# A change to a kernel

A Trainium2 kernel in raw Bass. Each change is traced through the code before it is run; then its result is given, and at the end why.

## The inputs

From the reference program:

~~~python
kernel_name = 'mk_conv_preact_d1_conv_nchw384_624409'
_drawn_inputs = setup_inputs
def setup_inputs(seed: int = 0):
    np.random.seed(seed)
    _w = jnp.asarray
    def _rec_inputs():
        import jax
        import jax.numpy as jnp
        _gk = jax.random.key(seed)
        x = -0.0001476 + 0.9999 * jax.random.normal(jax.random.fold_in(_gk, 1), (32, 384, 56, 56), jnp.float32)
        return x
    x = _rec_inputs()
    def _L0_conv_setup():
        import jax, jax.numpy as jnp
        import numpy as np
        B, C, H, W = (32, 384, 56, 56)
        key = jax.random.key(seed)
        k1, k2, k3 = jax.random.split(key, 3)
        x = jax.random.normal(k1, (B, C, H, W), dtype=jnp.float32)
        weight = jax.random.normal(k2, (C, 1, H, 1), dtype=jnp.float32) * 0.02
        bias = jax.random.normal(k3, (C,), dtype=jnp.float32)
        return {'x': x, 'weight': weight, 'bias': bias}
    _L0_conv_all = _L0_conv_setup()
    _L0_conv_in = {k: v for k, v in _L0_conv_all.items() if k in ('weight', 'bias', )}
    del _L0_conv_all
    return {
        "x": x,
        "L0_conv_weight": _L0_conv_in["weight"],
        "L0_conv_bias": _L0_conv_in["bias"],
    }
def setup_inputs(seed=0):
    import zlib
    import numpy as np
    out = dict(_drawn_inputs(seed))
    spreads = {}
    factors = {}
    for name, (base, spread) in spreads.items():
        noise = np.random.default_rng([zlib.crc32(name.encode()), seed]).standard_normal(out[name].shape)
        drawn = base * np.exp(spread * noise) if base else spread * noise
        out[name] = jnp.asarray(drawn.astype(out[name].dtype))
    for name, factor in factors.items():
        out[name] = (out[name] * factor).astype(out[name].dtype)
    return out
~~~

## The kernel

This version passes the check below.

~~~python
import itertools
from contextlib import ExitStack
import concourse.bass as bass
from concourse import mybir
ALU = mybir.AluOpType
ACT = mybir.ActivationFunctionType
AXIS = mybir.AxisListType
F32 = mybir.dt.float32
B, C, H, W = 32, 384, 56, 56
GROUPS = 32
CG = C // GROUPS
EPS = 1e-5
PAR = 2
P = 128
SIDE = P // PAR
QUARTER = SIDE // 2
LANES = ((4, 5, 6, 3), (0, 1, 2, 3))
SHARED = 3
SPARE_ROWS = ((3, QUARTER), (P - QUARTER + 3, P))
DATA = PAR * H
PIECES = ((0, P, 2, 0), (1, P, 4, 64), (35, 99, 4, 96))
WIDE = (3, P, 4)
WIDE_ROWS = 32
WIDE_SLOTS = (0, 1)
BP = 8
HALVES = 2
CH = CG // HALVES
ROW = CH * W
FREE = BP * ROW
N = BP * W
UNITS = GROUPS * B // (PAR * BP)
PER_GROUP = UNITS // GROUPS
COUNT = CG * H * W
SUBS = HALVES * BP * 2
BLOCK = SIDE * CG
TAPS = PAR * BLOCK
XS = 6
NS = 2
RS = 4
BANKS = 6
KEEP = 4
LEAD_STATS = 3
LEAD_COEF = 2
LEAD_NORM = 1
DVE_CH = (0, 2, 4, 6, 8, 10)
ACT_CH = (1, 3, 5, 7, 9, 11)
def row_of(i):
    q, g, j = i // QUARTER, i % QUARTER // 4, i % 4
    return 8 * LANES[q][j] + g
def is_data(p):
    return not (p % 4 == 3 and any(a <= p < b for a, b in SPARE_ROWS))
def through(channels, u, c):
    return u * len(channels) + sum(k <= c for k in channels)
def build(nc, x, wide, taps, bias, out):
    with ExitStack() as ctx:
        def sb(name, shape):
            return ctx.enter_context(nc.sbuf_tensor(name, shape, F32))
        def psum(name, shape):
            return ctx.enter_context(nc.psum_tensor(name, shape, F32))
        def sem(name):
            return ctx.enter_context(nc.semaphore(name))
        xt = sb("xt", [P, XS, HALVES, FREE])
        xn = sb("xn", [P, NS, HALVES, FREE])
        kept = sb("kept", [P, KEEP, N])
        runs = sb("runs", [P, 2, TAPS])
        bias_all = sb("bias_all", [P, C])
        neg_mean = sb("neg_mean", [P, P])
        avg = sb("avg", [P, P])
        avg_dev = sb("avg_dev", [P, P])
        eps = sb("eps", [P, 1])
        warm = sb("warm", [P, 1])
        three_halves = sb("three_halves", [P, BP])
        st = sb("st", [P, RS, HALVES, BP, 6])
        mpart = sb("mpart", [P, BP, 2])
        msum = sb("msum", [P, RS, BP])
        nmean = sb("nmean", [P, RS, BP])
        dev = sb("dev", [P, RS, SUBS])
        var = sb("var", [P, RS, BP])
        std = sb("std", [P, RS, BP])
        r0 = sb("r0", [P, RS, BP])
        hv = sb("hv", [P, BP])
        newt = sb("newt", [P, BP])
        rstd = sb("rstd", [P, RS, BP])
        shift = sb("shift", [P, RS, BP])
        conv = [psum(f"conv{p}", [P, 512]) for p in range(BANKS)]
        p_mean = psum("p_mean", [P, 512])
        p_var = psum("p_var", [P, 512])
        slot_zeroed = [sem(f"slot_zeroed{s}") for s in range(XS)]
        x_loaded = [[sem(f"x_loaded{s}_{h}") for h in range(HALVES)] for s in range(XS)]
        out_stored = [[sem(f"out_stored{s}_{h}") for h in range(HALVES)] for s in range(XS)]
        taps_loaded = [sem(f"taps_loaded{s}") for s in range(2)]
        bias_loaded = sem("bias_loaded")
        consts_set = sem("consts_set")
        runs_zeroed = sem("runs_zeroed")
        taps_laid = sem("taps_laid")
        pool_link = sem("pool_link")
        stats_ready = sem("stats_ready")
        msum_ready = sem("msum_ready")
        mean_ready = sem("mean_ready")
        nmean_ready = sem("nmean_ready")
        dev_ready = sem("dev_ready")
        pvar_ready = sem("pvar_ready")
        var_ready = sem("var_ready")
        std_ready = sem("std_ready")
        r0_ready = sem("r0_ready")
        coef_ready = sem("coef_ready")
        norm_ready = sem("norm_ready")
        conv_ready = sem("conv_ready")
        dve_taken = sem("dve_taken")
        act_evicted = sem("act_evicted")
        pool_added = sem("pool_added")
        def channel_of(tile, slot, c):
            half = tile[0:P, slot, c // CH, :].rearrange("k (b c w) -> k b c w", b=BP, c=CH)
            return half[:, :, c % CH, :]
        def bias_of(u, c):
            k = u // PER_GROUP * CG + c
            return bias_all[:, k:k + 1]
        def kept_of(u, c):
            return kept[:, (through(ACT_CH, u, c) - 1) % KEEP, :].rearrange("k (b w) -> k b w", b=BP)
        def bank(c):
            return conv[c % BANKS][:, 0:N]
        def bank_bw(c):
            return bank(c).rearrange("k (b w) -> k b w", b=BP)
        block = ctx.enter_context(nc.Block())
        @block.sync
        def _(sp):
            def load(n, h):
                if n >= UNITS:
                    return
                slot = n % XS
                if n >= XS:
                    sp.wait_ge(out_stored[slot][h], 16 * len(PIECES) * (n // XS))
                for a, b, step, row in PIECES[:2]:
                    sp.dma_start(xt[a:b:step, slot, h, :], x[n, row:row + len(range(a, b, step)), h, :]
                                 ).then_inc(x_loaded[slot][h], 16)
                if n in WIDE_SLOTS:
                    a, b, step = WIDE
                    sp.dma_start(xt[a:b:step, slot, h, :], wide[n, :, h, :]).then_inc(x_loaded[slot][h], 16)
                else:
                    a, b, step, row = PIECES[2]
                    sp.dma_start(xt[a:b:step, slot, h, :], x[n, row:DATA, h, :]).then_inc(x_loaded[slot][h], 16)
            def load_taps(g):
                sp.dma_start(runs[0:SIDE, g % 2, 0:BLOCK], taps[g]).then_inc(taps_loaded[g % 2], 16)
            def store(u, h):
                last = (h + 1) * CH - 1
                sp.wait_ge(dve_taken, through(DVE_CH, u, last))
                sp.wait_ge(pool_added, through(ACT_CH, u, last))
                for a, b, step, row in PIECES:
                    sp.dma_start(out[u, row:row + len(range(a, b, step)), h, :], xt[a:b:step, u % XS, h, :]
                                 ).then_inc(out_stored[u % XS][h], 16)
            for h in range(HALVES):
                load(0, h)
            for h in range(HALVES):
                load(1, h)
            sp.wait_ge(runs_zeroed, 1)
            load_taps(0)
            sp.dma_start(bias_all[:], bias).then_inc(bias_loaded, 16)
            for n in range(2, XS):
                sp.wait_ge(slot_zeroed[n], 1)
                for h in range(HALVES):
                    load(n, h)
                if n == 3:
                    load_taps(1)
            for u in range(UNITS):
                for h in range(HALVES):
                    store(u, h)
                    g = u // PER_GROUP + 2
                    if h == 1 and u % PER_GROUP == PER_GROUP - 1 and g < GROUPS:
                        load_taps(g)
                    if u >= 1:
                        load(u - 1 + XS, h)
            for s in range(XS):
                for h in range(HALVES):
                    sp.wait_ge(out_stored[s][h], 16 * len(PIECES) * len(range(s, UNITS, XS)))
        @block.gpsimd
        def _(pool):
            link = itertools.count(1)
            def chained(ins):
                ins.then_inc(pool_link, 1)
                pool.wait_ge(pool_link, next(link))
            part = 1.0 / (H * SUBS // BP)
            for m, value in ((neg_mean, -part), (avg, 1.0 / COUNT), (avg_dev, part)):
                chained(nc.gpsimd.memset(m[:], 0.0))
                for par in range(PAR):
                    side = slice(par * SIDE, (par + 1) * SIDE)
                    chained(nc.gpsimd.memset(m[side, side], value))
                for a, b in SPARE_ROWS:
                    chained(nc.gpsimd.memset(m[:, a:b:4], 0.0))
            nc.gpsimd.memset(three_halves[:], 1.5).then_inc(consts_set, 1)
            pool.wait_ge(consts_set, 2)
            nc.gpsimd.memset(xt[:, 4, :, :], 0.0).then_inc(slot_zeroed[4], 1)
            def add_means(n):
                r = n % RS
                pool.wait_ge(stats_ready, n + 1)
                chained(nc.gpsimd.tensor_tensor(
                    mpart[:], st[:, r, 0, :, :].rearrange("k b (e f) -> k b e f", e=2)[:, :, :, 1],
                    st[:, r, 1, :, :].rearrange("k b (e f) -> k b e f", e=2)[:, :, :, 1], ALU.add))
                nc.gpsimd.tensor_tensor(msum[:, r, :], mpart[:, :, 0], mpart[:, :, 1], ALU.add
                                        ).then_inc(msum_ready, 1)
            def deviations(n):
                r = n % RS
                pool.wait_ge(nmean_ready, n + 1)
                d = dev[:, r, :].rearrange("k (h b e) -> k h b e", h=HALVES, b=BP)
                for h in range(HALVES):
                    means = st[:, r, h, :, :].rearrange("k b (e f) -> k b e f", e=2)[:, :, :, 1]
                    nm = nmean[:, r, :].rearrange("k (b o) -> k b o", o=1).broadcast_to([P, BP, 2])
                    ins = nc.gpsimd.tensor_tensor(d[:, h], means, nm, ALU.add)
                    ins.then_inc(pool_link, 1)
                    top = next(link)
                pool.wait_ge(pool_link, top)
                nc.gpsimd.tensor_tensor(dev[:, r, :], dev[:, r, :], dev[:, r, :], ALU.mult).then_inc(dev_ready, 1)
            def newton(n):
                r = n % RS
                pool.wait_ge(var_ready, n + 1)
                chained(nc.gpsimd.tensor_scalar(hv[:], var[:, r, :], EPS, -0.5, ALU.add, ALU.mult))
                pool.wait_ge(r0_ready, n + 1)
                chained(nc.gpsimd.tensor_tensor(newt[:], r0[:, r, :], r0[:, r, :], ALU.mult))
                chained(nc.gpsimd.tensor_tensor(newt[:], newt[:], hv[:], ALU.mult))
                chained(nc.gpsimd.tensor_tensor(newt[:], newt[:], three_halves[:], ALU.add))
                chained(nc.gpsimd.tensor_tensor(rstd[:, r, :], newt[:], r0[:, r, :], ALU.mult))
                nc.gpsimd.tensor_tensor(shift[:, r, :], nmean[:, r, :], rstd[:, r, :], ALU.mult
                                        ).then_inc(coef_ready, 1)
            def add_x(u, c):
                pool.wait_ge(act_evicted, through(ACT_CH, u, c))
                cell = channel_of(xt, u % XS, c)
                nc.gpsimd.tensor_tensor(cell, cell, kept_of(u, c), ALU.add).then_inc(pool_added, 1)
            for n in range(LEAD_COEF):
                add_means(n)
                deviations(n)
                newton(n)
            add_means(LEAD_COEF)
            nc.gpsimd.memset(xt[:, 5, :, :], 0.0).then_inc(slot_zeroed[5], 1)
            for u in range(UNITS):
                n = u + LEAD_COEF
                add_x(u, ACT_CH[0])
                if n < UNITS:
                    deviations(n)
                for c in ACT_CH[1:4]:
                    add_x(u, c)
                if n < UNITS:
                    newton(n)
                add_x(u, ACT_CH[4])
                if n + 1 < UNITS:
                    add_means(n + 1)
                add_x(u, ACT_CH[5])
        @block.vector
        def _(dve):
            nc.vector.memset(eps[:], EPS).then_inc(consts_set, 1)
            nc.vector.memset(runs[:], 0.0).then_inc(runs_zeroed, 1)
            def stats(n, k0, k1):
                for k in range(k0, k1):
                    h, b = k // BP, k % BP
                    if b == 0:
                        dve.wait_ge(x_loaded[n % XS][h], 16 * len(PIECES) * (n // XS + 1))
                    ins = nc.vector.bn_stats(st[:, n % RS, h, b, :], xt[0:P, n % XS, h, b * ROW:(b + 1) * ROW])
                if k1 == HALVES * BP:
                    ins.then_inc(stats_ready, 1)
            def lay_out(g):
                dve.wait_ge(taps_loaded[g % 2], 16 * (g // 2 + 1))
                src = runs[0:SIDE, g % 2, 0:BLOCK].rearrange("k (t j c) -> k t j c", j=4, c=CG)
                dst = runs[SIDE:P, g % 2, BLOCK:TAPS].rearrange("k (t j c) -> k t j c", j=4, c=CG)
                nc.vector.tensor_copy(dst[:, :, 0:SHARED, :], src[:, :, 0:SHARED, :])
                nc.vector.tensor_copy(dst[:, 0:8, SHARED, :], src[:, 8:16, SHARED, :]).then_inc(taps_laid, 1)
            def add_vars(n):
                dve.wait_ge(pvar_ready, n + 1)
                parts = p_var[:, n % RS * SUBS:(n % RS + 1) * SUBS]
                nc.vector.tensor_reduce(var[:, n % RS, :], parts.rearrange("k (h b e) -> k b h e", h=HALVES, b=BP),
                                        AXIS.XY, ALU.add).then_inc(var_ready, 1)
            def invert(n):
                dve.wait_ge(std_ready, n + 1)
                nc.vector.reciprocal(r0[:, n % RS, :], std[:, n % RS, :]).then_inc(r0_ready, 1)
            def take(u, c):
                dve.wait_ge(conv_ready, u * CG + c + 1)
                cell = channel_of(xt, u % XS, c)
                nc.vector.scalar_tensor_tensor(out=cell, in0=bank_bw(c), scalar=bias_of(u, c), in1=cell,
                                               op0=ALU.add, op1=ALU.add).then_inc(dve_taken, 1)
            ALL = HALVES * BP
            stats(0, 0, ALL)
            stats(1, 0, ALL // 2)
            add_vars(0)
            stats(1, ALL // 2, ALL * 3 // 4)
            invert(0)
            stats(1, ALL * 3 // 4, ALL)
            lay_out(0)
            stats(2, 0, ALL // 2)
            add_vars(1)
            stats(2, ALL // 2, ALL * 3 // 4)
            invert(1)
            stats(2, ALL * 3 // 4, ALL)
            dve.wait_ge(bias_loaded, 16)
            ends = (3, 6, 8, 11, 13, 16)
            for u in range(UNITS):
                for k, c in enumerate(DVE_CH):
                    if u + LEAD_STATS < UNITS:
                        stats(u + LEAD_STATS, ends[k - 1] if k else 0, ends[k])
                    take(u, c)
                    if k == 1 and u % PER_GROUP == PER_GROUP - 1 and u + 1 < UNITS:
                        lay_out((u + 1) // PER_GROUP)
                    if u + LEAD_COEF < UNITS:
                        if k == 3:
                            add_vars(u + LEAD_COEF)
                        if k == 4:
                            invert(u + LEAD_COEF)
        @block.scalar
        def _(act):
            def negmean(n):
                act.wait_ge(mean_ready, n + 1)
                nc.scalar.copy(nmean[:, n % RS, :], p_mean[:, n % RS * BP:(n % RS + 1) * BP]
                               ).then_inc(nmean_ready, 1)
            def root(n):
                act.wait_ge(var_ready, n + 1)
                nc.scalar.activation(std[:, n % RS, :], var[:, n % RS, :], ACT.Sqrt, bias=eps[:, 0:1]
                                     ).then_inc(std_ready, 1)
            def normalize(n, b0, b1):
                if b0 == 0:
                    act.wait_ge(coef_ready, n + 1)
                    if n >= NS:
                        act.wait_ge(conv_ready, (n - NS + 1) * CG)
                for b in range(b0, b1):
                    part = slice(b * ROW, (b + 1) * ROW)
                    ins = nc.scalar.activation(xn[:, n % NS, :, part], xt[0:P, n % XS, :, part], ACT.Identity,
                                               scale=rstd[:, n % RS, b:b + 1], bias=shift[:, n % RS, b:b + 1])
                if b1 == BP:
                    ins.then_inc(norm_ready, 1)
            def evict(u, c):
                act.wait_ge(conv_ready, u * CG + c + 1)
                if through(ACT_CH, u, c) > KEEP:
                    act.wait_ge(pool_added, through(ACT_CH, u, c) - KEEP)
                nc.scalar.activation(kept_of(u, c), bank_bw(c), ACT.Identity, bias=bias_of(u, c)
                                     ).then_inc(act_evicted, 1)
            for n in (2, 3):
                nc.scalar.memzero(xt[:, n, :, :]).then_inc(slot_zeroed[n], 1)
            act.wait_ge(consts_set, 2)
            nc.scalar.activation(warm[:], eps[:], ACT.Sqrt)
            negmean(0)
            root(0)
            negmean(1)
            normalize(0, 0, 2)
            root(1)
            normalize(0, 2, BP)
            act.wait_ge(bias_loaded, 16)
            for u in range(UNITS):
                n, m = u + LEAD_NORM, u + LEAD_COEF
                if n < UNITS:
                    normalize(n, 0, 2)
                evict(u, ACT_CH[0])
                if m < UNITS:
                    negmean(m)
                if n < UNITS:
                    normalize(n, 2, 4)
                evict(u, ACT_CH[1])
                if n < UNITS:
                    normalize(n, 4, 5)
                evict(u, ACT_CH[2])
                if n < UNITS:
                    normalize(n, 5, 7)
                evict(u, ACT_CH[3])
                if m < UNITS:
                    root(m)
                if n < UNITS:
                    normalize(n, 7, BP)
                for c in ACT_CH[4:]:
                    evict(u, c)
        @block.tensor
        def _(pe):
            def mean(n):
                pe.wait_ge(msum_ready, n + 1)
                nc.tensor.matmul(p_mean[:, n % RS * BP:(n % RS + 1) * BP], neg_mean[:], msum[:, n % RS, :],
                                 start=True, stop=True).then_inc(mean_ready, 1)
            def variance(n):
                r = n % RS
                dst = p_var[:, r * SUBS:(r + 1) * SUBS]
                squares = st[:, r].rearrange("k h b (e f) -> k (h b e) f", e=2)[:, :, 2]
                pe.wait_ge(dev_ready, n + 1)
                nc.tensor.matmul(dst, avg[:], squares, start=True, stop=False)
                nc.tensor.matmul(dst, avg_dev[:], dev[:, r, :], start=False, stop=True).then_inc(pvar_ready, 1)
            def convolve(u, c):
                if c == 0:
                    pe.wait_ge(norm_ready, u + 1)
                    if u % PER_GROUP == 0:
                        pe.wait_ge(taps_laid, u // PER_GROUP + 1)
                before = u * CG + c - BANKS
                if before >= 0:
                    v, k = before // CG, before % CG
                    if k in DVE_CH:
                        pe.wait_ge(dve_taken, through(DVE_CH, v, k))
                    else:
                        pe.wait_ge(act_evicted, through(ACT_CH, v, k))
                lay = runs[:, u // PER_GROUP % 2, :].rearrange("k (m c) -> k m c", c=CG)
                nc.tensor.matmul(bank(c), lay[:, :, c], channel_of(xn, u % NS, c), start=True, stop=True
                                 ).then_inc(conv_ready, 1)
            pe.wait_ge(consts_set, 2)
            for n in range(LEAD_COEF):
                mean(n)
                variance(n)
            for u in range(UNITS):
                n = u + LEAD_COEF
                for c in range(CG):
                    convolve(u, c)
                    if n < UNITS:
                        if c == 2:
                            mean(n)
                        if c == 5:
                            variance(n)
def kernel(x, L0_conv_weight, L0_conv_bias):
    import numpy as np
    import concourse.bacc as bacc
    from concourse.bass_utils import run_bass_kernel_spmd
    x = np.asarray(x)
    rows = np.array([row_of(p % SIDE) for a, b, step, _ in PIECES for p in range(a, b, step)])
    sides = np.array([p // SIDE for a, b, step, _ in PIECES for p in range(a, b, step)])
    xs = x.reshape(PER_GROUP, BP, PAR, GROUPS, HALVES, CH, H, W).transpose(3, 0, 2, 6, 4, 1, 5, 7)
    xs = np.ascontiguousarray(xs).reshape(UNITS, PAR, H, HALVES, FREE)
    placed = xs[:, sides, rows]
    held = [is_data(p) for p in range(*WIDE)]
    wide = np.zeros((len(WIDE_SLOTS), WIDE_ROWS, HALVES, FREE), np.float32)
    wide[:, held] = placed[list(WIDE_SLOTS), PIECES[2][3]:]
    w = np.asarray(L0_conv_weight).reshape(GROUPS, CG, H)
    side_rows = np.array([row_of(i) for i in range(SIDE)])
    lag = (side_rows[:, None] - side_rows[None, :]) % H
    ws = np.take(w, lag, axis=2).transpose(0, 2, 3, 1)
    ws = np.where(np.array([is_data(i) for i in range(SIDE)])[:, None], ws, np.float32(0))
    ws = np.ascontiguousarray(ws).reshape(GROUPS, SIDE, BLOCK)
    bs = np.zeros((P, C), np.float32)
    bs[[is_data(p) for p in range(P)]] = np.asarray(L0_conv_bias)
    nc = bacc.Bacc("TRN2", target_bir_lowering=False, num_devices=1)
    arrays = {"x": placed, "wide": wide, "taps": ws, "bias": bs}
    aps = [nc.dram_tensor(k, a.shape, F32, kind="ExternalInput").ap() for k, a in arrays.items()]
    out = nc.dram_tensor("out", (UNITS, DATA, HALVES, FREE), F32, kind="ExternalOutput").ap()
    build(nc, *aps, out)
    got = run_bass_kernel_spmd(nc, [arrays], core_ids=[0]).results[0]["out"]
    y = np.empty((UNITS, PAR, H, HALVES, FREE), np.float32)
    y[:, sides, rows] = got
    got = y.reshape(GROUPS, PER_GROUP, PAR, H, HALVES, BP, CH, W).transpose(1, 5, 2, 0, 4, 6, 3, 7)
    return np.ascontiguousarray(got).reshape(B, C, H, W)
~~~

## The check

Each version is built for the chip and then run in the instruction-level simulator with its race detector on. The run must end, and the outputs must be finite and agree with the reference within bounds. A version can fail by a data race, a semaphore race, a deadlock, NaN or inf, wrong values, a read of memory that it has not written, or a refusal by the build. The simulator fills memory that was never written with NaN and refuses most reads of bytes that still belong to an earlier tile. The race detector takes semaphore waits and drains, with what follows from them, as order. Queue order serves between TensorE's matmuls and transposes, except in the row-tile case below; on another engine it does not order a compute instruction's write after an earlier compute instruction's read, whatever the distance. It also counts as data races, when nothing orders them, two engines on one PSUM bank and 32-partition quadrant, reads included; two matmuls from different row tiles of one tiling mode into one bank and quadrant; and two Pool instructions in which different Q7 cores both read or both write the same 16 partitions, the cores being counted from each operand's start partition. A wait on an engine's compute instruction covers its earlier compute instructions. Most reads of SBUF or PSUM bytes last written under another tensor's name are refused, padding included.

## Change 1, to the kernel above

~~~diff
--- before.py
+++ after.py
@@ -12,11 +12,12 @@
 EPS = 1e-5
 PAR = 2
 P = 128
-SIDE = P // PAR
-QUARTER = SIDE // 2
-LANES = ((4, 5, 6, 3), (0, 1, 2, 3))
-SHARED = 3
-SPARE_ROWS = ((3, QUARTER), (P - QUARTER + 3, P))
+QUARTER = 32
+GAP = None
+LANES = (((GAP, GAP, GAP, GAP), (0, 1, 2, GAP), (3, 4, 5, 6), (GAP, GAP, GAP, GAP)),
+         ((0, 1, 2, GAP), (GAP, GAP, GAP, 6), (GAP, GAP, GAP, GAP), (3, 4, 5, GAP)))
+INNER = slice(QUARTER, 3 * QUARTER)
+LAST_ODD = (35, 64, 4)
 DATA = PAR * H
 PIECES = ((0, P, 2, 0), (1, P, 4, 64), (35, 99, 4, 96))
 WIDE = (3, P, 4)
@@ -32,8 +33,11 @@
 PER_GROUP = UNITS // GROUPS
 COUNT = CG * H * W
 SUBS = HALVES * BP * 2
-BLOCK = SIDE * CG
-TAPS = PAR * BLOCK
+TAPS = P * CG
+INNER_ROWS = 2 * QUARTER
+INNER_TAPS = INNER_ROWS * CG
+ODD_ROWS = 8
+COPIES = 4
 XS = 6
 NS = 2
 RS = 4
@@ -44,14 +48,15 @@
 LEAD_NORM = 1
 DVE_CH = (0, 2, 4, 6, 8, 10)
 ACT_CH = (1, 3, 5, 7, 9, 11)
-def row_of(i):
-    q, g, j = i // QUARTER, i % QUARTER // 4, i % 4
-    return 8 * LANES[q][j] + g
-def is_data(p):
-    return not (p % 4 == 3 and any(a <= p < b for a, b in SPARE_ROWS))
+def place(p):
+    q, g, j = p // QUARTER, p % QUARTER // 4, p % 4
+    for par in range(PAR):
+        if LANES[par][q][j] is not GAP:
+            return par, 8 * LANES[par][q][j] + g
+    return None
 def through(channels, u, c):
     return u * len(channels) + sum(k <= c for k in channels)
-def build(nc, x, wide, taps, bias, out):
+def build(nc, x, wide, inner_taps, outer_taps, bias, out):
     with ExitStack() as ctx:
         def sb(name, shape):
             return ctx.enter_context(nc.sbuf_tensor(name, shape, F32))
@@ -67,6 +72,10 @@
         neg_mean = sb("neg_mean", [P, P])
         avg = sb("avg", [P, P])
         avg_dev = sb("avg_dev", [P, P])
+        spots = sb("spots", [P, ODD_ROWS])
+        is_odd = sb("is_odd", [P, 1])
+        is_even = sb("is_even", [P, 1])
+        same = sb("same", [P, P])
         eps = sb("eps", [P, 1])
         warm = sb("warm", [P, 1])
         three_halves = sb("three_halves", [P, BP])
@@ -88,7 +97,8 @@
         slot_zeroed = [sem(f"slot_zeroed{s}") for s in range(XS)]
         x_loaded = [[sem(f"x_loaded{s}_{h}") for h in range(HALVES)] for s in range(XS)]
         out_stored = [[sem(f"out_stored{s}_{h}") for h in range(HALVES)] for s in range(XS)]
-        taps_loaded = [sem(f"taps_loaded{s}") for s in range(2)]
+        inner_loaded = [sem(f"inner_loaded{s}") for s in range(2)]
+        outer_loaded = [sem(f"outer_loaded{s}") for s in range(2)]
         bias_loaded = sem("bias_loaded")
         consts_set = sem("consts_set")
         runs_zeroed = sem("runs_zeroed")
@@ -140,7 +150,11 @@
                     a, b, step, row = PIECES[2]
                     sp.dma_start(xt[a:b:step, slot, h, :], x[n, row:DATA, h, :]).then_inc(x_loaded[slot][h], 16)
             def load_taps(g):
-                sp.dma_start(runs[0:SIDE, g % 2, 0:BLOCK], taps[g]).then_inc(taps_loaded[g % 2], 16)
+                a, b, step = LAST_ODD
+                sp.dma_start(runs[INNER, g % 2, QUARTER * CG:QUARTER * CG + INNER_TAPS], inner_taps[g]
+                             ).then_inc(inner_loaded[g % 2], 16)
+                outer = runs[a:b:step, g % 2, :].rearrange("k (r t) -> k r t", r=4)[:, 0:4:3, :]
+                sp.dma_start(outer, outer_taps[g]).then_inc(outer_loaded[g % 2], 16)
             def store(u, h):
                 last = (h + 1) * CH - 1
                 sp.wait_ge(dve_taken, through(DVE_CH, u, last))
@@ -178,14 +192,29 @@
             def chained(ins):
                 ins.then_inc(pool_link, 1)
                 pool.wait_ge(pool_link, next(link))
+            first, _, step = LAST_ODD
+            chained(nc.gpsimd.memset(spots[:], 0.0))
+            chained(nc.gpsimd.affine_select(out=spots[:], in_=spots[:], compare_op=ALU.not_equal, fill=1.0,
+                                            base=-first, pattern=[[-step, ODD_ROWS]], channel_multiplier=1))
+            for n in (4, 2, 1):
+                chained(nc.gpsimd.tensor_tensor(spots[:, 0:n], spots[:, 0:n], spots[:, n:2 * n], ALU.add))
+            chained(nc.gpsimd.memset(is_odd[:], 0.0))
+            for q in (0, 3):
+                chained(nc.gpsimd.memset(is_odd[q * QUARTER:(q + 1) * QUARTER, :], 1.0))
+            chained(nc.gpsimd.tensor_tensor(is_odd[:], is_odd[:], spots[:, 0:1], ALU.add))
+            chained(nc.gpsimd.tensor_scalar(is_even[:], is_odd[:], -1.0, 1.0, ALU.mult, ALU.add))
+            chained(nc.gpsimd.memset(same[:], 0.0))
+            for par, flag in ((0, is_even), (1, is_odd)):
+                for q in range(4):
+                    held = [j for j in range(4) if LANES[par][q][j] is not GAP]
+                    if held:
+                        lo, width = held[0], len(held)
+                        cols = same[:, q * QUARTER:(q + 1) * QUARTER].rearrange("k (g j) -> k g j", j=4)
+                        wide_flag = flag[:].rearrange("k (g j) -> k g j", j=1).broadcast_to([P, 8, width])
+                        chained(nc.gpsimd.tensor_copy(cols[:, :, lo:lo + width], wide_flag))
             part = 1.0 / (H * SUBS // BP)
             for m, value in ((neg_mean, -part), (avg, 1.0 / COUNT), (avg_dev, part)):
-                chained(nc.gpsimd.memset(m[:], 0.0))
-                for par in range(PAR):
-                    side = slice(par * SIDE, (par + 1) * SIDE)
-                    chained(nc.gpsimd.memset(m[side, side], value))
-                for a, b in SPARE_ROWS:
-                    chained(nc.gpsimd.memset(m[:, a:b:4], 0.0))
+                chained(nc.gpsimd.tensor_scalar(m[:], same[:], value, None, ALU.mult))
             nc.gpsimd.memset(three_halves[:], 1.5).then_inc(consts_set, 1)
             pool.wait_ge(consts_set, 2)
             nc.gpsimd.memset(xt[:, 4, :, :], 0.0).then_inc(slot_zeroed[4], 1)
@@ -220,6 +249,14 @@
                 chained(nc.gpsimd.tensor_tensor(rstd[:, r, :], newt[:], r0[:, r, :], ALU.mult))
                 nc.gpsimd.tensor_tensor(shift[:, r, :], nmean[:, r, :], rstd[:, r, :], ALU.mult
                                         ).then_inc(coef_ready, 1)
+            def lay_out(g, q):
+                if q == 1:
+                    pool.wait_ge(inner_loaded[g % 2], 16 * (g // 2 + 1))
+                src = runs[q * QUARTER:(q + 1) * QUARTER, g % 2, :].rearrange("k (r t c) -> k r t c", r=4, c=4 * CG)
+                at = (0, 3)[q - 1] * QUARTER
+                dst = runs[at:at + QUARTER, g % 2, :].rearrange("k (r t c) -> k r t c", r=4, c=4 * CG)
+                nc.gpsimd.tensor_copy(dst[:, 0:4:3, :, 0:3 * CG], src[:, 1:3, :, 0:3 * CG]).then_inc(taps_laid, 1)
+                nc.gpsimd.tensor_copy(dst[:, 1, :, 3 * CG:4 * CG], src[:, 2, :, 3 * CG:4 * CG]).then_inc(taps_laid, 1)
             def add_x(u, c):
                 pool.wait_ge(act_evicted, through(ACT_CH, u, c))
                 cell = channel_of(xt, u % XS, c)
@@ -229,14 +266,22 @@
                 deviations(n)
                 newton(n)
             add_means(LEAD_COEF)
+            lay_out(0, 1)
+            lay_out(0, 2)
             nc.gpsimd.memset(xt[:, 5, :, :], 0.0).then_inc(slot_zeroed[5], 1)
             for u in range(UNITS):
                 n = u + LEAD_COEF
                 add_x(u, ACT_CH[0])
                 if n < UNITS:
                     deviations(n)
-                for c in ACT_CH[1:4]:
-                    add_x(u, c)
+                next_group = u % PER_GROUP == PER_GROUP - 1 and u + 1 < UNITS
+                add_x(u, ACT_CH[1])
+                if next_group:
+                    lay_out((u + 1) // PER_GROUP, 1)
+                add_x(u, ACT_CH[2])
+                if next_group:
+                    lay_out((u + 1) // PER_GROUP, 2)
+                add_x(u, ACT_CH[3])
                 if n < UNITS:
                     newton(n)
                 add_x(u, ACT_CH[4])
@@ -255,12 +300,6 @@
                     ins = nc.vector.bn_stats(st[:, n % RS, h, b, :], xt[0:P, n % XS, h, b * ROW:(b + 1) * ROW])
                 if k1 == HALVES * BP:
                     ins.then_inc(stats_ready, 1)
-            def lay_out(g):
-                dve.wait_ge(taps_loaded[g % 2], 16 * (g // 2 + 1))
-                src = runs[0:SIDE, g % 2, 0:BLOCK].rearrange("k (t j c) -> k t j c", j=4, c=CG)
-                dst = runs[SIDE:P, g % 2, BLOCK:TAPS].rearrange("k (t j c) -> k t j c", j=4, c=CG)
-                nc.vector.tensor_copy(dst[:, :, 0:SHARED, :], src[:, :, 0:SHARED, :])
-                nc.vector.tensor_copy(dst[:, 0:8, SHARED, :], src[:, 8:16, SHARED, :]).then_inc(taps_laid, 1)
             def add_vars(n):
                 dve.wait_ge(pvar_ready, n + 1)
                 parts = p_var[:, n % RS * SUBS:(n % RS + 1) * SUBS]
@@ -281,7 +320,6 @@
             stats(1, ALL // 2, ALL * 3 // 4)
             invert(0)
             stats(1, ALL * 3 // 4, ALL)
-            lay_out(0)
             stats(2, 0, ALL // 2)
             add_vars(1)
             stats(2, ALL // 2, ALL * 3 // 4)
@@ -294,8 +332,6 @@
                     if u + LEAD_STATS < UNITS:
                         stats(u + LEAD_STATS, ends[k - 1] if k else 0, ends[k])
                     take(u, c)
-                    if k == 1 and u % PER_GROUP == PER_GROUP - 1 and u + 1 < UNITS:
-                        lay_out((u + 1) // PER_GROUP)
                     if u + LEAD_COEF < UNITS:
                         if k == 3:
                             add_vars(u + LEAD_COEF)
@@ -378,7 +414,9 @@
                 if c == 0:
                     pe.wait_ge(norm_ready, u + 1)
                     if u % PER_GROUP == 0:
-                        pe.wait_ge(taps_laid, u // PER_GROUP + 1)
+                        g = u // PER_GROUP
+                        pe.wait_ge(taps_laid, COPIES * (g + 1))
+                        pe.wait_ge(outer_loaded[g % 2], 16 * (g // 2 + 1))
                 before = u * CG + c - BANKS
                 if before >= 0:
                     v, k = before // CG, before % CG
@@ -407,24 +445,30 @@
     import concourse.bacc as bacc
     from concourse.bass_utils import run_bass_kernel_spmd
     x = np.asarray(x)
-    rows = np.array([row_of(p % SIDE) for a, b, step, _ in PIECES for p in range(a, b, step)])
-    sides = np.array([p // SIDE for a, b, step, _ in PIECES for p in range(a, b, step)])
+    places = [place(p) for p in range(P)]
+    held = [p for a, b, step, _ in PIECES for p in range(a, b, step)]
+    sides = np.array([places[p][0] for p in held])
+    rows = np.array([places[p][1] for p in held])
     xs = x.reshape(PER_GROUP, BP, PAR, GROUPS, HALVES, CH, H, W).transpose(3, 0, 2, 6, 4, 1, 5, 7)
     xs = np.ascontiguousarray(xs).reshape(UNITS, PAR, H, HALVES, FREE)
     placed = xs[:, sides, rows]
-    held = [is_data(p) for p in range(*WIDE)]
+    full = [places[p] is not None for p in range(*WIDE)]
     wide = np.zeros((len(WIDE_SLOTS), WIDE_ROWS, HALVES, FREE), np.float32)
-    wide[:, held] = placed[list(WIDE_SLOTS), PIECES[2][3]:]
+    wide[:, full] = placed[list(WIDE_SLOTS), PIECES[2][3]:]
     w = np.asarray(L0_conv_weight).reshape(GROUPS, CG, H)
-    side_rows = np.array([row_of(i) for i in range(SIDE)])
-    lag = (side_rows[:, None] - side_rows[None, :]) % H
-    ws = np.take(w, lag, axis=2).transpose(0, 2, 3, 1)
-    ws = np.where(np.array([is_data(i) for i in range(SIDE)])[:, None], ws, np.float32(0))
-    ws = np.ascontiguousarray(ws).reshape(GROUPS, SIDE, BLOCK)
+    ws = np.zeros((GROUPS, P, P, CG), np.float32)
+    for par in range(PAR):
+        at = np.array([p for p in range(P) if places[p] and places[p][0] == par])
+        row = np.array([places[p][1] for p in at])
+        lag = (row[:, None] - row[None, :]) % H
+        ws[:, at[:, None], at[None, :]] = np.take(w, lag, axis=2).transpose(0, 2, 3, 1)
+    inner = np.ascontiguousarray(ws[:, INNER, INNER]).reshape(GROUPS, INNER_ROWS, INNER_TAPS)
+    outer = ws[:, slice(*LAST_ODD)].reshape(GROUPS, ODD_ROWS, 4, QUARTER * CG)[:, :, [0, 3]]
+    outer = np.ascontiguousarray(outer)
     bs = np.zeros((P, C), np.float32)
-    bs[[is_data(p) for p in range(P)]] = np.asarray(L0_conv_bias)
+    bs[held] = np.asarray(L0_conv_bias)
     nc = bacc.Bacc("TRN2", target_bir_lowering=False, num_devices=1)
-    arrays = {"x": placed, "wide": wide, "taps": ws, "bias": bs}
+    arrays = {"x": placed, "wide": wide, "inner_taps": inner, "outer_taps": outer, "bias": bs}
     aps = [nc.dram_tensor(k, a.shape, F32, kind="ExternalInput").ap() for k, a in arrays.items()]
     out = nc.dram_tensor("out", (UNITS, DATA, HALVES, FREE), F32, kind="ExternalOutput").ap()
     build(nc, *aps, out)
~~~

### Trace

1. The hunks, in order.
- Constants: SIDE, SHARED and SPARE_ROWS go. QUARTER=32, a per-parity LANES table, INNER=32:96 and LAST_ODD=(35,64,4) come in.
- TAPS=128·12=1536 as before, INNER_TAPS=768, ODD_ROWS=8, COPIES=4.
- `place` replaces `row_of` and `is_data`; `build` takes `inner_taps` and `outer_taps`.
- New SBUF tensors: `spots`, `is_odd`, `is_even`, `same`.
- `taps_loaded` becomes `inner_loaded` and `outer_loaded`.
- `load_taps` issues two DMAs into `runs`.
- Pool builds `same` and derives `neg_mean`, `avg`, `avg_dev` from it.
- A Pool `lay_out(g, q)` makes two copies within `runs`, each incrementing `taps_laid`.
- It is called in the Pool prologue and in the loop for odd u.
- The DVE `lay_out` and its two calls are removed.
- PE waits on `taps_laid >= 4(g+1)` and on `outer_loaded`.
- The host builds places, `wide`, `inner`, `outer` and `bs`.

2. Placement. Partition p has q=p//32, j=p%4.
- Parity 0: q1 j0..2 hold lanes 0,1,2 and q2 j0..3 hold lanes 3..6, giving 24+32=56 rows.
- Parity 1: q0 j0..2 hold lanes 0,1,2, q1 j3 holds lane 6 and q3 j0..2 hold lanes 3,4,5, giving 56 rows.
- Gaps are j=3 in q0 and q3, the same 16 partitions as the old SPARE_ROWS.
- PIECES cover 64 even partitions, 32 with p%4=1, and 35..95 step 4 (16), 112 in all, each with a place. `full` has 16 true entries of 32, matching `placed[:, 96:]`. The placement is consistent.

3. The mask.
- `affine_select` evaluates p−35−4i and fills 1.0 where the not-equal test fails, on the reading its arguments suggest; the Trainium skill does not say how the instruction selects. That marks partitions 35..63 step 4.
- The folds n=4,2,1 sum these marks into column 0. `is_odd` is then 1 on q0, q3 and q1 j3.
- `same` columns of parity 0 (q1 j0..2, q2 all) take `is_even`. Columns of parity 1 (q0 j0..2, q1 lo=3 width 1, q3 j0..2) take `is_odd`. Gap columns keep the memset 0.
- Gap rows carry 1 but multiply statistics of zero data, as the old side blocks did.
- `part` = 1/(56·32//8) = 1/224 is unchanged.
- Every instruction is `chained`, and `three_halves` with `consts_set` follows the last wait. The memsets at partitions 0 and 96 follow a wait on the whole memset, so ordering holds here.

4. Contents of `runs`.
- The inner DMA fills partitions 32..95, columns 384:1152 (column quarters 1 and 2).
- The outer DMA fills partitions 35..63 step 4, column quarters 0 and 3. The two regions are disjoint.
- For q=1 the destination is partitions 0..31. The first copy moves source quarters 1,2, j0..2 (lanes 0-2 and 3-5) to destination quarters 0,3, which hold lanes 0-2 and 3-5 of parity 1.
- The second copy moves source quarter 2, j3 (lane 6) to destination quarter 1, j3 (lane 6 of parity 1).
- Source rows q1 j3 are parity 1 against parity 0 columns, hence zero, and land on gap rows.
- For q=2 the destination is partitions 96..127, with source lanes 3,4,5. Source j3 (lane 6, nonzero) lands on gap rows 99.., where `xn` is zero because `shift` = nmean·rstd has nmean 0 through the zero columns. The values agree with the circulant.

5. Removed waits. The DVE `lay_out` carried the wait on `taps_loaded`. The Pool version waits on `inner_loaded` at q=1, and q=2 follows behind that wait on the same sequencer. `runs_zeroed` reaches Pool through SP's wait and the DMA semaphore.

6. Semaphore counts.
- g=0 gives four increments and PE waits for 4. For g=1, laid in u=1, PE waits for 8 at u=2. For g=31, laid in u=61, it waits for 128 at u=62.
- Can group g+1's increments meet group g's wait? They are issued at u=2g+1 behind `act_evicted` for that unit, which follows PE passing the wait. They cannot.
- `inner_loaded[1]` waits are 16 at g=1 and 32 at g=3, one DMA each per group.

7. Overwriting `runs` against earlier readers.
- `load_taps(g+2)` follows `store(2g+1, 1)`, which waits on `pool_added` through channel 11 of that unit. That lies after Pool's reads in `lay_out(g)` and after the last matmul of group g.
- `lay_out(g+1)` writes the slot last read by the matmuls of group g−1. `add_x(u, 1)` has waited on `act_evicted` for unit 2g+1, which follows `conv_ready` of later matmuls. Both cases are ordered.

8. Neighbours on Pool inside one `lay_out`. The two copies carry `then_inc(taps_laid, 1)` with no wait between them. Both read from start partition 32 and write from start partition 0 (q=1). Cores 0 and 1 do both reads and both writes, and the written columns are disjoint. No conflict arises within the pair.

9. Neighbours across calls, in the prologue: `add_means(2)`, `lay_out(0, 1)`, `lay_out(0, 2)`, then the `xt` memset.
- The last instruction of `add_means(2)` writes `msum` on all 128 partitions with `.then_inc(msum_ready, 1)`. Pool never waits on `msum_ready`.
- The next Pool wait is `inner_loaded`, a DMA semaphore that says nothing of that add. The copy therefore runs unordered with it.
- In the add, core 2 reads partitions 32..47 (`mpart`) and core 0 reads 0..15. In the copy, counting from start partition 32, core 0 reads partitions 32..47.
- Different cores thus both read the same 16 partitions. The check's rule names partitions, not bytes.
- The Trainium skill, page "GPSIMD Engine Reference", states that consecutive Pool instructions are no barrier between the cores.

10. The calls that follow.
- `lay_out(0, 2)` reads 64..95 and writes 96..127 with cores 0,1. `lay_out(0, 1)` touches 32..63 and 0..31, so the two calls do not overlap.
- The memset `xt[:, 5, :, :]` follows with no wait, and core 6 writes 96..111 while core 0 of the copy writes the same partitions.
- In the loop, u=1: `add_x(1, 3)` is unchained and reads all partitions, then `lay_out(1, 1)` reads 32..63 shifted. `add_x(1, 5)` waits only on `act_evicted`. Through `evict`'s `pool_added` wait, that reaches four adds back and not the copies.
- The same pattern recurs for every odd u up to 61.
- The passing Pool code started every operand at partition 0, so its core counts always agreed. The shifted copies are new to this engine.

11. Legality and space. `runs` is SBUF, which Pool may access, and start partitions 0, 32, 64 and 96 with 32 rows are quadrant starts. The copies have three free dims. Growth is about 0.6 KiB per partition. The Trainium skill does not say whether a partition-shifting Pool copy is refused, so no refusal follows from the printed lines.

12. Weighing. Values, counts and cross-engine order close. The partition-shifted Pool copies have no wait on the preceding or following full-width Pool instruction, and this holds on every schedule. It is first met between the `msum` add of `add_means(2)` and the first copy of `lay_out(0, 1)`. A build refusal is possible but unsupported. The remaining doubt is whether the detector also demands overlapping bytes, in which case the version would pass. The forecast is a data race.

Verdict before the run: it fails with a data race (chance of passing: 30 in 100).

### Result

The version failed with a data race.

~~~text
RaceCondition: Serialization hazard (Pool instruction with Q7 core 2 reading SBUF partitions 32-47 then Pool instruction with Q7 core 0 reading SBUF partitions 32-47): the earlier instruction is Pool instruction #50 and engine Pool is only synchronized with Pool instructions through #49 when the current instruction issues; two Q7 cores both reading, or both writing, the same 16 SBUF partitions at the same time can corrupt data and hang the Pool engine (seen on trn2 hardware). Make the Pool engine wait for the earlier instruction's completion before it issues the current one.
Earlier instruction:
I-1366 :  PL TensorTensor wait:S[pool_link]>=36 out=[dt.float32@msum_set+16:[[32, 128], [1, 8]]] in=[dt.float32@mpart_set:[[16, 128], [2, 8]], dt.float32@mpart_set+1:[[16, 128], [2, 8]]] op=AluOpType.add  update:S[msum_ready]++1
Current instruction:
I-1368 :  PL TensorCopy wait:S[inner_loaded0]>=16 out=[dt.float32@runs_set:[[3072, 32], [1152, 2], [48, 8], [1, 36]]] in=[dt.float32@runs_set+98688:[[3072, 32], [48, 16], [1, 36]]]  update:S[taps_laid]++1
~~~

## Trying a fix

Step 9 found it: Pool #50, the `msum` add, signals only `msum_ready`, while `pool_link` covers #49, so core 2 and core 0 both read partitions 32-47. Waits on the preceding add and on `taps_laid` after each pair mend that and step 10's sites, keeping the copies.

~~~diff
--- before.py
+++ after.py
@@ -258,4 +258,5 @@
                 nc.gpsimd.tensor_copy(dst[:, 0:4:3, :, 0:3 * CG], src[:, 1:3, :, 0:3 * CG]).then_inc(taps_laid, 1)
                 nc.gpsimd.tensor_copy(dst[:, 1, :, 3 * CG:4 * CG], src[:, 2, :, 3 * CG:4 * CG]).then_inc(taps_laid, 1)
+                pool.wait_ge(taps_laid, COPIES * g + 2 * q)
             def add_x(u, c):
                 pool.wait_ge(act_evicted, through(ACT_CH, u, c))
@@ -267,4 +268,5 @@
                 newton(n)
             add_means(LEAD_COEF)
+            pool.wait_ge(msum_ready, LEAD_COEF + 1)
             lay_out(0, 1)
             lay_out(0, 2)
@@ -278,7 +280,9 @@
                 add_x(u, ACT_CH[1])
                 if next_group:
+                    pool.wait_ge(pool_added, through(ACT_CH, u, ACT_CH[1]))
                     lay_out((u + 1) // PER_GROUP, 1)
                 add_x(u, ACT_CH[2])
                 if next_group:
+                    pool.wait_ge(pool_added, through(ACT_CH, u, ACT_CH[2]))
                     lay_out((u + 1) // PER_GROUP, 2)
                 add_x(u, ACT_CH[3])
~~~

Each shifted pair now starts after every earlier Pool instruction and ends before the next. The counts close: `msum_ready` is 3 in the prologue, `pool_added` is 6u+2 and 6u+3, and `taps_laid` is 4g+2q. Only Pool raises these semaphores, so the waits cannot deadlock and later increments follow them. The mask and the tap layout had not been checked to the end by the failed run, but they close on paper. Chance of passing: 88 in 100.

The patched version passed the check.

The run confirms the patch, though no chip ran it. It cures the reported race and keeps the Pool copies, giving up their overlap with neighbouring Pool work. No run tested the loop waits or the `taps_laid` wait alone. One wait orders more than needed: between `lay_out(0, 1)` and `lay_out(0, 2)`, whose reads and writes share no partitions. The code shows no further place to mend.

## Why change 1 failed

The rule comes from the check and the message: two unordered Pool instructions may not have different Q7 cores both reading, or both writing, the same 16 partitions. Before the change DVE made the `runs` copies, and the Pool memsets from partition 64 were `chained`.

The message says the overlap can corrupt data and hang Pool on trn2. The Trainium skill, "GPSIMD Engine Reference", adds that a read of partitions which another core wrote can be stale.

The trace in hindsight. The forecast was right, and step 9 decided it. Step 10 is false in "started every operand at partition 0": `memset(m[side, side], value)` for par=1 started at partition 64, protected by `chained`. The result settles step 12's doubt: overlapping bytes are not required. It settles step 11 for the build: the shifted copy was accepted. Step 11's "The copies have three free dims" is false for the second copy, whose destination `dst[:, 1, :, 3 * CG:4 * CG]` has two. Step 8 holds: the patched version passed with no wait inside a pair. Step 3 guessed how `affine_select` selects; the patched version's simulator pass supports that guess. The further neighbours in step 10 (the `xt[:, 5, :, :]` memset and the `add_x` calls) were not run alone; the patched version closes them with waits.

To carry over. If different cores both read, or both write, the same 16 partitions, Pool must wait for the earlier instruction's completion before it issues the later one. Different tensors do not remove the conflict; a pair without such an overlap, as `lay_out(0, 1)` and `lay_out(0, 2)`, needs no wait under this rule.
